# A change to a kernel

A Trainium2 kernel in raw Bass. Each change is traced through the code before it is run; then its result is given, and at the end why.

## The inputs

The reference program's inputs, by name, type and shape:

~~~text
L0_attn_x: float32 [2, 1024, 128]
L0_attn_w_qkv: float32 [384, 128]
L0_attn_w_out: float32 [128, 128]
L0_attn_b_out: float32 [128]
L0_ffn_Wg: float32 [128, 8]
L0_ffn_w1: float32 [128, 512]
L0_ffn_w2: float32 [512, 128]
L1_attn_in_proj_w: float32 [512, 128]
L1_attn_in_proj_b: float32 [512]
L1_attn_conv_w: float32 [256, 1, 4]
L1_attn_conv_b: float32 [256]
L1_attn_x_proj_w: float32 [40, 256]
L1_attn_dt_proj_w: float32 [256, 8]
L1_attn_dt_proj_b: float32 [256]
L1_attn_A_log: float32 [256, 16]
L1_attn_D_param: float32 [256]
L1_attn_out_proj_w: float32 [128, 256]
L1_attn_out_proj_b: float32 [128]
L1_ffn_w_up: float32 [512, 128]
L1_ffn_w_down: float32 [128, 512]
~~~

## The kernel

This version passes the check below. Parts that the changes do not touch are left out, as marked.

~~~python
from contextlib import ExitStack
import concourse.bass as bass
from concourse import mybir
F32 = mybir.dt.float32
BF16 = mybir.dt.bfloat16
ALU = mybir.AluOpType
ACT = mybir.ActivationFunctionType
AX = mybir.AxisListType
P = 128
CH = 512
TPC = CH // P
LN_EPS = 1e-5
# ... lines 13 to 19 stand in the diff
    T = B * L
    NT = T // P
    NC = T // CH
    TPB = L // P
    E = Wg.shape[1]
    DFF = w1.shape[1]
    KB = DFF // P
    H, HD, WIN = 16, 8, 64
    JG = 4
    HPG = H // JG
    DI = in_wT.shape[1] // 2
    HV = DI // P
    DC = conv_w.shape[1]
    NS = A_log.shape[1]
    RK = dt_wT.shape[0]
    KS3 = 3 * 2 * NS
    x_src = x_in.rearrange("b (t p) d -> p (b t) d", p=P)
    x_dst = out.rearrange("b (t p) d -> p (b t) d", p=P)
    with ExitStack() as ctx:
        def sb(name, shape, dt=F32):
            return ctx.enter_context(nc.sbuf_tensor(name, shape, dt))
        def sem(name):
            return ctx.enter_context(nc.semaphore(name))
# ... lines 43 to 46 left out
        wg = sb("wg", [P, E])
        w1s = sb("w1s", [P, DFF])
        w2s = sb("w2s", [P, KB, P])
        wup = sb("wup", [P, DFF])
        wdn = sb("wdn", [P, KB, P])
# ... lines 52 to 59 left out
        aneg = sb("aneg", [P, HV * NS])
        dpar = sb("dpar", [P, HV])
        wop = sb("wop", [P, HV, P])
        bop = sb("bop", [1, P])
        ident = sb("ident", [P, P])
        identb = sb("identb", [P, P], BF16)
        ones = sb("ones", [P, P])
        mask = sb("mask", [P, NT, P], BF16)
# ... lines 68 to 83 stand in the diff
        xn = sb("xn", [P, CH])
        xT = sb("xT", [P, CH])
        hT = sb("hT", [P, KB, CH])
        hsq = sb("hsq", [P, KB, CH])
        top = sb("top", [P, TPC, 8])
        topd = sb("topd", [P, TPC, 8])
        tope = sb("tope", [P, TPC, 8])
        gz = sb("gz", [P, 8, TPC])
        g12 = sb("g12", [P, TPC, 2])
        gn = sb("gn", [P, TPC, 2])
        gs = sb("gs", [P, TPC])
        aw = sb("aw", [P, DFF])
        asum = sb("asum", [P, 2])
        thr = sb("thr", [P, 4])
        xw = sb("xw", [P, P // 2 + P])
        qm = sb("qm", [P, HPG, P])
        kT = sb("kT", [P, P // 2 + P])
        va = sb("va", [P, 2, H, HD + 1])
# ... lines 102 to 104 left out
        rden = sb("rden", [P, H])
        cx = sb("cx", [P, H, HD])
        cxT = sb("cxT", [P, P])
        xb = sb("xb", [P, 2, HV, DC - 1 + CH])
# ... lines 109 to 115 left out
        delta = sb("delta", [P, HV, L])
        ea = sb("ea", [P, HV, L])
        eb = sb("eb", [P, HV, L])
        du = sb("du", [P, HV, L])
        dA = sb("dA", [P, HV, L])
# ... lines 121 to 127 stand in the diff
        psT, psD = bk45[:, 0:512], bk45[:, 512:1024]
# ... lines 129 to 173 stand in the diff
        dA_done = [sem(f"dA_done{h}") for h in range(HV)]
        scanned = [sem(f"scanned{h}") for h in range(HV)]
        hC_done = [sem(f"hC_done{h}") for h in range(HV)]
        reduced = [sem(f"reduced{h}") for h in range(HV)]
        def xs(tok0, n):
            return x[:, bass.ds(tok0, n)]
        def carry_wait_vector():
            nc.vector.tensor_copy(carrier[:, 0:1], half[:, 0:1])
        def carry_wait_pool():
            nc.gpsimd.tensor_tensor(carrier[:, 1:2], half[:, 0:1], half[:, 0:1], ALU.mult)
        def stepper(eng, s, base):
            count = [0]
            def link(ins):
                count[0] += 1
# ... lines 188 to 232 stand in the diff
                    last = nc.vector.max(top[:, i, :], psG[:, i * 8:(i + 1) * 8])
                link(last)
# ... lines 235 to 247 stand in the diff
                                                          scalar=gs[:, i:i + 1], in1=xs(at_, D),
# ... lines 249 to 308 stand in the diff
                pe.wait_ge(xT_s, idx)
            for i in range(TPC):
                last = nc.tensor.transpose(psT[:, i * P:(i + 1) * P], xn[:, i * P:(i + 1) * P], ident[:, :])
            last.then_inc(xpose_s, 1)
        def ffn_tensor(pe, f):
            def up(c):
                pe.wait_ge(f.xT, c + 1)
                if not f.ternary:
                    if not isinstance(c, int) or c > 0:
                        pe.wait_ge(f.topd, c + FREE)
                    for i in range(TPC):
                        last = nc.tensor.matmul(psG[:, i * 8:(i + 1) * 8], xT[:, i * P:(i + 1) * P], wg[:, :],
                                                start=True, stop=True)
                    last.then_inc(f.logit, 1)
                for k in range(KB):
                    nc.tensor.matmul(bank[k][:, :], f.w_up[:, k * P:(k + 1) * P], xT[:, :],
                                     start=True, stop=True).then_inc(f.up, 1)
            def down(c):
                if not isinstance(c, int) or c > 0:
                    pe.wait_ge(f.xupd, c + FREE)
                for k in range(KB):
                    pe.wait_ge(f.h, c * KB + k + 1)
                    for i in range(TPC):
                        last = nc.tensor.matmul(psD[:, i * P:(i + 1) * P], hT[:, k, i * P:(i + 1) * P],
                                                f.w_down[:, k, :], start=(k == 0 and i == 0), stop=(k == KB - 1),
                                                skip_group_check=True)
                last.then_inc(f.down, 1)
                if f.ternary:
                    for k in range(KB):
                        pe.wait_ge(f.hsq, c * KB + k + 1)
                        for i in range(TPC):
                            last = nc.tensor.matmul(psG[:, i:i + 1], hsq[:, k, i * P:(i + 1) * P], ones[:, 0:1],
                                                    start=(k == 0 and i == 0), stop=(k == KB - 1),
                                                    skip_group_check=True)
                    last.then_inc(f.ssq, 1)
            transposes(pe, f.xn, f.xpose, f.xT, 0)
            with pe.Fori(0, NC - 1) as c:
                up(c)
                transposes(pe, f.xn, f.xpose, f.xT, c + 1)
                down(c)
            up(NC - 1)
            down(NC - 1)
        def copy_xT(act, xpose_s, xT_s, used_s, used, idx):
# ... lines 352 to 354 left out
            nc.scalar.copy(xT[:, :], psT).then_inc(xT_s, 1)
        def ffn_scalar(act, f):
            def hidden(c):
                for k in range(KB):
                    act.wait_ge(f.up, c * KB + k + 1)
                    nc.scalar.activation(hT[:, k, :], bank[k][:, :], f.func).then_inc(f.h, 1)
# ... lines 361 to 366 stand in the diff
                copy_xT(act, f.xpose, f.xT, f.up, (c + 1) * KB, c + 1)
                if not f.ternary:
                    gate(c)
            hidden(NC - 1)
            if not f.ternary:
                gate(NC - 1)
# ... lines 373 to 377 left out
        def attn_vector(dve):
            dve.wait_ge(moe0.xupd, NC + FREE)
# ... lines 380 to 386 stand in the diff
                dve.wait_ge(at["rden"], t + 1)
                nc.vector.tensor_tensor(cx[:, :, :], psO[:, :, 0:HD],
                                        rden[:, :].rearrange("p (h o) -> p h o", o=1).to_broadcast([P, H, HD]),
                                        ALU.mult).then_inc(at["cx"], 1)
            def soften(t, j):
                s3d = bank[j][:, :].rearrange("p (a k) -> p a k", a=HPG)
                dve.wait_ge(at["s"], t * JG + j + 1)
                nc.vector.tensor_reduce(smax[:, j * HPG:(j + 1) * HPG], s3d, AX.X, ALU.max).then_inc(at["max"], 1)
# ... lines 395 to 400 left out
            def update(t):
                dve.wait_ge(at["op"], t + 1)
                nc.vector.tensor_tensor(xs(t * D, D), psP, xs(t * D, D), ALU.add).then_inc(at["xupd"], 1)
# ... lines 404 to 413 left out
            ln(0)
            over_tiles(dve, body)
# ... lines 416 to 424 stand in the diff
            psX = psD[:, 288:288 + P]
            psPT = [psT, psG]
            def xpose(t):
                pe.wait_ge(at["xn"], t + 1)
                if not isinstance(t, int) or t > 1:
                    pe.wait_ge(at["xupd"], t - 1)
                nc.tensor.transpose(psX, xn[:, 0:P], ident[:, :]).then_inc(at["xpose"], 1)
            def qkv(t):
# ... lines 433 to 507 left out
                nc.tensor.transpose(psX, cx[:, :, :].rearrange("p h e -> p (h e)"), ident[:, :]).then_inc(at["cxt"], 1)
# ... lines 509 to 517 left out
        def attn_scalar(act):
# ... lines 519 to 568 left out
            def copy_ctx(t):
                act.wait_ge(at["cxt"], t + 1)
                nc.scalar.copy(cxT[:, :], psX).then_inc(at["cxs"], 1)
# ... lines 572 to 575 left out
        CPB = L // CH
        PROJ = 2 * HV
# ... lines 578 to 584 stand in the diff
                if not isinstance(c, int) or c > 0:
                    dve.wait_ge(m1["u"], c + FREE)
                for k in range(DC):
                    for h in range(HV):
                        src = xb[:, r, h, k:k + CH]
# ... lines 590 to 604 left out
            for r in range(CPB):
                if r < CPB - 1:
                    ln(c0 + r + 1)
# ... lines 608 to 614 stand in the diff
                if not isinstance(c, int) or c > 0:
                    pe.wait_ge(m1["xb"], c * HV + FREE)
                    pe.wait_ge(m1["g"], c + FREE)
                for k in range(PROJ):
                    nc.tensor.matmul(bank[k][:, :], win[:, k * P:(k + 1) * P], xT[:, :],
                                     start=True, stop=True).then_inc(m1["proj"], 1)
# ... lines 621 to 625 left out
        def ssm1_scalar(act):
            def chunk(c, r, last):
# ... lines 628 to 639 left out
                i.then_inc(m1["g"], 1)
                if not last:
                    copy_xT(act, m1["xpose"], m1["xT"], m1["proj"], (c + 1) * PROJ, c + 1)
                act.wait_ge(m1["conv"], c + 1)
# ... lines 644 to 649 stand in the diff
                    chunk(b * CPB + r, r, False)
            for r in range(CPB):
                chunk((B - 1) * CPB + r, r, r == CPB - 1)
        def ssm2_vector(dve):
            with dve.Fori(0, B) as b:
# ... lines 655 to 668 left out
                dve.wait_ge(m2["ln"], b + 1)
                link(nc.vector.tensor_tensor(delta[:, :, :], delta[:, :, :], du[:, :, :], ALU.add))
                dve.wait_ge(m2["corr"], b + 1)
                link(nc.vector.tensor_tensor(delta[:, :, :], delta[:, :, :], eb[:, :, :], ALU.add))
                nc.vector.tensor_tensor(du[:, :, :], delta[:, :, :], u[:, :, bass.ds(b * L, L)],
# ... lines 674 to 689 stand in the diff
                        last = nc.vector.tensor_tensor(hC[:, h, r * CH:(r + 1) * CH], bank[h * CPB + r][:, :],
                                                       g[:, h, bass.ds(b * L + r * CH, CH)], ALU.mult)
                last.then_inc(m2["yg"], 1)
                dve.wait_ge(m2["op"], b + 1)
                nc.vector.tensor_tensor(xs(b * L, L), bk45[:, :], xs(b * L, L), ALU.add).then_inc(m2["xupd"], 1)
        def ssm2_pool(pool):
            with pool.Fori(0, B) as b:
                link = stepper(pool, m2["poolstep"], b)
                pool.wait_ge(m2["eb"], b + 1)
                carry_wait_pool()
# ... lines 700 to 712 stand in the diff
                pe.wait_ge(m2["xupd"], b + FREE)
                for r in range(CPB):
# ... lines 715 to 730 left out
                def spread(n):
                    k = b * NS + n
                    pe.wait_ge(m2["mul"], k * HV + FREE)
                    for r in range(CPB):
                        last = nc.tensor.matmul(bk45[:, r * CH:(r + 1) * CH], sel[:, n, :], s3[:, r * CH:(r + 1) * CH],
                                                start=True, stop=True)
                    last.then_inc(m2["B"], 1)
                    pe.wait_ge(m2["Cs"], k + FREE)
                    for r in range(CPB):
                        last = nc.tensor.matmul(bk67[:, r * CH:(r + 1) * CH], sel[:, n + NS, :],
                                                s3[:, r * CH:(r + 1) * CH], start=True, stop=True)
                    last.then_inc(m2["C"], 1)
                def reduce(n):
                    k = b * NS + n
                    for h in range(HV):
                        pe.wait_ge(hC_done[h], k + 1 + FREE)
                        for r in range(CPB):
                            last = nc.tensor.matmul(bank[h * CPB + r][:, :], ident[:, :], hC[:, h, r * CH:(r + 1) * CH],
# ... lines 749 to 757 stand in the diff
                    o = bk45[:, t * P:(t + 1) * P]
                    nc.tensor.matmul(o, ones[0:1, :], bop[0:1, :], start=True, stop=False)
                    for h in range(HV):
                        last = nc.tensor.matmul(o, hC[:, h, t * P:(t + 1) * P], wop[:, h, :],
# ... lines 762 to 767 stand in the diff
                nc.scalar.copy(xd[KS3:KS3 + RK, :], bk45[KS3:KS3 + RK, :]).then_inc(m2["xd"], 1)
                act.wait_ge(m2["dt"], b + 1)
# ... lines 770 to 774 left out
                act.wait_ge(m2["ea"], b + 1)
                nc.scalar.activation(eb[:, :, :], ea[:, :, :], ACT.Exp, scale=-1.0).then_inc(m2["eb"], 1)
# ... lines 777 to 797 stand in the diff
            (cw[:, :, :], conv_w.rearrange("(h p) k -> p h k", p=P)), (cb[:, :], conv_b),
            (wdt[KS3:KS3 + RK, :], dt_wT), (bdt[:, :], dt_b),
# ... lines 800 to 804 left out
        for r in range(3):
            loads.append((wx[:, :, r * 2 * NS:(r + 1) * 2 * NS], xpv[:, :, RK:RK + 2 * NS]))
        loads.append((wx[:, :, KS3:KS3 + RK], xpv[:, :, 0:RK]))
# ... lines 808 to 814 stand in the diff
                sp.sem_inc(s, FREE)
            for c in range(NC):
                sp.wait_ge(ter1.xupd, c + 1 + FREE)
                sp.dma_start(x_dst[:, c * TPC:(c + 1) * TPC, :],
                             x[:, c * CH:(c + 1) * CH].rearrange("p (t d) -> p t d", d=D)).then_inc(out_done, 16)
            sp.wait_ge(out_done, 16 * NC)
# ... lines 821 to 870 stand in the diff
            ssm2_pool(pool)
# ... lines 872 to 908 stand in the diff
            ssm1_vector(dve)
            ssm2_vector(dve)
# ... lines 911 to 925 stand in the diff
def kernel(**inputs):
    import numpy as _np
# ... lines 928 to 936 left out
    conv = plain("L1_attn_conv_w")
# ... lines 938 to 956 left out
~~~

## The check

Each version is built for the chip and then run in the instruction-level simulator with its race detector on. The run must end, and the outputs must be finite and agree with the reference within bounds. A version can fail by a data race, a semaphore race, a deadlock, NaN or inf, wrong values, a read of memory that it has not written, or a refusal by the build. The simulator fills memory that was never written with NaN and refuses most reads of bytes that still belong to an earlier tile.

## Change 1, to the kernel above

~~~diff
--- before.py
+++ after.py
@@ -13,7 +13,7 @@
 RMS_EPS = 1e-8
 F32_EPS = 1.1920928955078125e-07
 MASKED = -1.0e30
-FREE = 1
+FREE = 2
 def macaron_kernel(nc, x_in, w_qkvT, w_outT, b_out, Wg, w1, w2, in_wT, in_b, conv_w, conv_b,
                    xp_wT, dt_wT, dt_b, A_log, D_param, op_wT, op_b, upT, downT, out):
     B, L, D = x_in.shape
@@ -68,16 +68,15 @@
         qmask = sb("qmask", [P, HPG])
         sel = sb("sel", [KS3, 2 * NS, P], BF16)
         diagD = sb("diagD", [P, HV, P])
-        mhalf = sb("mhalf", [P, H])
         half = sb("half", [P, H])
-        mone = sb("mone", [P, H])
         lneps = sb("lneps", [P, TPC])
-        rmseps = sb("rmseps", [P, TPC])
+        zeros = sb("zeros", [P, TPC])
+        lnpow = sb("lnpow", [P, 2 * TPC])
         carrier = sb("carrier", [P, 2])
         stats = sb("stats", [P, TPC, 6])
         mv = sb("mv", [P, TPC, 2])
-        veps = sb("veps", [P, TPC])
-        rstd = sb("rstd", [P, TPC])
+        veps = sb("veps", [P, 2 * TPC])
+        powers = sb("powers", [P, 2 * TPC])
         sd = sb("sd", [P, TPC])
         rr = sb("rr", [P, TPC])
         nscale = sb("nscale", [P, TPC])
@@ -121,7 +120,7 @@
         dBu = sb("dBu", [P, HV, L])
         hst = sb("hst", [P, HV, L])
         hC = sb("hC", [P, HV, L])
-        Cs = sb("Cs", [P, L])
+        Cs = sb("Cs", [P, 2, L])
         bank = [ctx.enter_context(nc.psum_tensor(f"bank{i}", [P, 512], F32)) for i in range(4)]
         bk45 = ctx.enter_context(nc.psum_tensor("bk45", [P, 1024], F32))
         bk67 = ctx.enter_context(nc.psum_tensor("bk67", [P, 1024], F32))
@@ -129,45 +128,56 @@
         psG, psQ = bk67[:, 0:512], bk67[:, 512:1024]
         w_in = sem("w_in")
         x_inp = sem("x_inp")
+        w_moe = sem("w_moe")
         set_pool = sem("set_pool")
+        set_attn = sem("set_attn")
+        set_ssm = sem("set_ssm")
         set_pool_step = sem("set_pool_step")
         set_pe = sem("set_pe")
         set_act = sem("set_act")
         set_dve = sem("set_dve")
         set_dve_step = sem("set_dve_step")
         out_done = sem("out_done")
+        def layer_norm_semaphores(name, ternary=False):
+            return {
+                "stats": sem(name + "_stats"),
+                "ln_step": sem(name + "_lnstep"),
+                "nscale": sem(name + "_nscale") if ternary else None,
+                "veps": sem(name + "_veps"),
+                "rstd": sem(name + "_rstd"),
+                "xn": sem(name + "_xn"),
+                "xpose": sem(name + "_xpose"),
+            }
         class Ffn:
             def __init__(self, name, ternary, w_up, w_down, func):
                 self.ternary, self.w_up, self.w_down, self.func = ternary, w_up, w_down, func
-                self.stats = sem(name + "_stats")
-                self.ln_step = sem(name + "_lnstep")
-                self.rstd_step = sem(name + "_rstep")
-                self.rstd = sem(name + "_rstd")
-                self.xn = sem(name + "_xn")
-                self.xpose = sem(name + "_xpose")
+                self.ln = layer_norm_semaphores(name, ternary)
+                self.xn, self.xpose = self.ln["xn"], self.ln["xpose"]
                 self.xT = sem(name + "_xT")
                 self.up = sem(name + "_up")
                 self.h = sem(name + "_h")
-                self.logit = sem(name + "_logit")
                 self.gstep = sem(name + "_gstep")
-                self.topd = sem(name + "_topd")
-                self.tope = sem(name + "_tope")
-                self.gsum = sem(name + "_gsum")
-                self.gpstep = sem(name + "_gpstep")
-                self.scale = sem(name + "_scale")
-                self.hsq = sem(name + "_hsq")
-                self.ssq = sem(name + "_ssq")
                 self.down = sem(name + "_down")
                 self.xupd = sem(name + "_xupd")
+                if ternary:
+                    self.hsq = sem(name + "_hsq")
+                    self.ssq = sem(name + "_ssq")
+                    self.gsum = sem(name + "_gsum")
+                    self.rms = sem(name + "_rms")
+                else:
+                    self.logit = sem(name + "_logit")
+                    self.topd = sem(name + "_topd")
+                    self.tope = sem(name + "_tope")
+                    self.scale = sem(name + "_scale")
         moe0 = Ffn("moe0", False, w1s, w2s, ACT.Relu)
         moe1 = Ffn("moe1", False, w1s, w2s, ACT.Relu)
         ter0 = Ffn("ter0", True, wup, wdn, ACT.Gelu)
         ter1 = Ffn("ter1", True, wup, wdn, ACT.Gelu)
         at = {k: sem("at_" + k) for k in (
-            "stats", "ln_step", "rstd_step", "rstd", "xn", "xpose", "xw", "xsh", "qkv", "qk", "v", "s", "max", "sub",
-            "p", "pt", "pts", "pvg", "pv", "rden", "cx", "cxt", "cxs", "op", "xupd", "ksh")}
+            "xw", "xsh", "qkv", "qk", "v", "s", "max", "sub",
+            "p", "pt", "pts", "pvg", "pv", "rden", "cx", "cxt", "cxs", "op", "xupd", "ksh")} | layer_norm_semaphores("at")
         m1 = {k: sem("m1_" + k) for k in (
-            "stats", "ln_step", "rstd_step", "rstd", "xn", "xpose", "xT", "proj", "xb", "carry", "cstep", "conv", "u", "g")}
+            "xT", "proj", "xb", "cstep", "conv", "u", "g")} | layer_norm_semaphores("m1")
         m2 = {k: sem("m2_" + k) for k in (
             "xp", "s3step", "r3", "xd", "dt", "ea", "eb", "ln", "poolstep", "corr", "dstep", "delta",
             "B", "C", "Cs", "mul", "yg", "op", "xupd")}
@@ -188,45 +198,50 @@
                 ins.then_inc(s, 1)
                 eng.wait_ge(s, base + count[0])
             return link
-        LN_DVE = 1
-        LN_POOL = {False: 1, True: 6}
-        def ln_vector(dve, stats_s, step_s, rstd_s, xn_s, xpose_s, idx, tok0, nt, scale):
-            link = stepper(dve, step_s, idx * LN_DVE)
+        LN_DVE = {False: 1, True: 4}
+        def ln_stats(dve, r, idx, tok0, nt, ternary):
+            link = stepper(dve, r["ln_step"], idx * LN_DVE[ternary])
             for i in range(nt):
                 last = nc.vector.bn_stats(stats[:, i, :], xs(tok0 + i * D, D))
             link(last)
             carry_wait_vector()
             for i in range(nt):
                 last = nc.vector.bn_aggr(mv[:, i, :], stats[:, i, :])
-            last.then_inc(stats_s, 1)
-            dve.wait_ge(step_s, idx * LN_DVE + 1)
-            dve.wait_ge(rstd_s, idx + 1)
+            last.then_inc(r["stats"], 1)
+        def ln_apply(dve, r, idx, tok0, nt, ternary):
+            dve.wait_ge(r["rstd"], idx + 1)
+            scale = powers[:, 0:nt]
+            if ternary:
+                link = stepper(dve, r["ln_step"], idx * LN_DVE[ternary] + 1)
+                link(nc.vector.tensor_tensor(rr[:, 0:nt], powers[:, TPC:TPC + nt], powers[:, 0:nt], ALU.mult))
+                carry_wait_vector()
+                nc.vector.tensor_scalar(rr[:, 0:nt], rr[:, 0:nt], RMS_EPS, None, ALU.add).then_inc(r["ln_step"], 1)
+                dve.wait_ge(r["ln_step"], idx * LN_DVE[ternary] + 3)
+                nc.vector.reciprocal(sd[:, 0:nt], rr[:, 0:nt]).then_inc(r["ln_step"], 1)
+                dve.wait_ge(r["ln_step"], idx * LN_DVE[ternary] + 4)
+                scale = nscale[:, 0:nt]
+                nc.vector.tensor_tensor(scale, powers[:, 0:nt], sd[:, 0:nt], ALU.mult).then_inc(r["nscale"], 1)
+                dve.wait_ge(r["nscale"], idx + 1)
             if not isinstance(idx, int) or idx > 0:
-                dve.wait_ge(xpose_s, idx)
+                dve.wait_ge(r["xpose"], idx)
             for i in range(nt):
                 last = nc.vector.tensor_scalar(xn[:, i * D:(i + 1) * D], xs(tok0 + i * D, D), mv[:, i, 0:1],
                                                scale[:, i:i + 1], ALU.subtract, ALU.mult)
-            last.then_inc(xn_s, 1)
-        def ln_pool(pool, stats_s, step_s, rstd_s, idx, nt, ternary):
-            link = stepper(pool, step_s, idx * LN_POOL[ternary])
-            pool.wait_ge(stats_s, idx + 1)
-            link(nc.gpsimd.tensor_tensor(veps[:, 0:nt], mv[:, 0:nt, 1], lneps[:, 0:nt], ALU.add))
-            if not ternary:
-                nc.gpsimd.tensor_tensor(rstd[:, 0:nt], veps[:, 0:nt], mhalf[:, 0:nt], ALU.pow).then_inc(rstd_s, 1)
-                return
-            link(nc.gpsimd.tensor_tensor(rstd[:, 0:nt], veps[:, 0:nt], mhalf[:, 0:nt], ALU.pow))
-            link(nc.gpsimd.tensor_tensor(sd[:, 0:nt], mv[:, 0:nt, 1], half[:, 0:nt], ALU.pow))
-            link(nc.gpsimd.tensor_tensor(rr[:, 0:nt], sd[:, 0:nt], rstd[:, 0:nt], ALU.mult))
-            link(nc.gpsimd.tensor_tensor(veps[:, 0:nt], rr[:, 0:nt], rmseps[:, 0:nt], ALU.add))
-            link(nc.gpsimd.tensor_tensor(rr[:, 0:nt], veps[:, 0:nt], mone[:, 0:nt], ALU.pow))
-            nc.gpsimd.tensor_tensor(nscale[:, 0:nt], rstd[:, 0:nt], rr[:, 0:nt], ALU.mult).then_inc(rstd_s, 1)
+            last.then_inc(r["xn"], 1)
+        def ln_pool(pool, r, idx, nt, ternary):
+            pool.wait_ge(r["stats"], idx + 1)
+            last = nc.gpsimd.tensor_tensor(veps[:, 0:nt], mv[:, 0:nt, 1], lneps[:, 0:nt], ALU.add)
+            n = nt
+            if ternary:
+                last = nc.gpsimd.tensor_tensor(veps[:, TPC:2 * TPC], mv[:, :, 1], zeros[:, 0:TPC], ALU.add)
+                n = 2 * TPC
+            last.then_inc(r["veps"], 1)
+            pool.wait_ge(r["veps"], idx + 1)
+            nc.gpsimd.tensor_tensor(powers[:, 0:n], veps[:, 0:n], lnpow[:, 0:n], ALU.pow).then_inc(r["rstd"], 1)
         def ffn_vector(dve, f, before, count):
             dve.wait_ge(before, count)
-            scale = nscale if f.ternary else rstd
-            def ln(c):
-                ln_vector(dve, f.stats, f.ln_step, f.rstd, f.xn, f.xpose, c, c * CH, TPC, scale)
             def gate(c):
-                link = stepper(dve, f.gstep, c)
+                link = stepper(dve, f.gstep, c * 8)
                 dve.wait_ge(f.logit, c + 1)
                 carry_wait_vector()
                 for i in range(TPC):
@@ -235,13 +250,29 @@
                 nc.vector.tensor_tensor(topd[:, :, :], top[:, :, :], top[:, :, 0:1].to_broadcast([P, TPC, 8]),
                                         ALU.subtract).then_inc(f.topd, 1)
                 dve.wait_ge(f.tope, c + 1)
-                nc.vector.tensor_reduce(gz[:, 0, :], tope[:, :, :], AX.X, ALU.add).then_inc(f.gsum, 1)
+                link(nc.vector.tensor_reduce(gz[:, 0, :], tope[:, :, :], AX.X, ALU.add))
+                link(nc.vector.reciprocal(gz[:, 1, :], gz[:, 0, :]))
+                link(nc.vector.tensor_tensor(g12[:, :, :], tope[:, :, 0:2],
+                                             gz[:, 1, :].rearrange("p (i o) -> p i o", o=1).to_broadcast([P, TPC, 2]),
+                                             ALU.mult))
+                link(nc.vector.tensor_tensor(gz[:, 2, :], g12[:, :, 0], g12[:, :, 1], ALU.add))
+                link(nc.vector.tensor_scalar(gz[:, 3, :], gz[:, 2, :], F32_EPS, 2.0, ALU.max, ALU.mult))
+                link(nc.vector.reciprocal(gz[:, 4, :], gz[:, 3, :]))
+                link(nc.vector.tensor_tensor(gn[:, :, :], g12[:, :, :],
+                                             gz[:, 4, :].rearrange("p (i o) -> p i o", o=1).to_broadcast([P, TPC, 2]),
+                                             ALU.mult))
+                nc.vector.tensor_tensor(gs[:, :], gn[:, :, 0], gn[:, :, 1], ALU.add).then_inc(f.scale, 1)
             def rms(c):
+                link = stepper(dve, f.gstep, c * 2)
                 dve.wait_ge(f.ssq, c + 1 + FREE)
                 nc.vector.tensor_scalar(gz[:, 0, :], psG[:, 0:TPC], 1.0 / DFF, None, ALU.mult).then_inc(f.gsum, 1)
+                dve.wait_ge(f.rms, c + 1)
+                link(nc.vector.tensor_scalar(gz[:, 2, :], gz[:, 1, :], RMS_EPS, 2.0, ALU.add, ALU.mult))
+                link(nc.vector.reciprocal(gs[:, :], gz[:, 2, :]))
             def update(c):
                 dve.wait_ge(f.down, c + 1)
-                dve.wait_ge(f.scale, c + 1)
+                if not f.ternary:
+                    dve.wait_ge(f.scale, c + 1)
                 for i in range(TPC):
                     at_ = c * CH + i * D
                     last = nc.vector.scalar_tensor_tensor(out=xs(at_, D), in0=psD[:, i * D:(i + 1) * D],
@@ -249,60 +280,41 @@
                                                           op0=ALU.mult, op1=ALU.add)
                 last.then_inc(f.xupd, 1)
             side = rms if f.ternary else gate
-            ln(0)
-            with dve.Fori(0, NC - 1) as c:
-                ln(c + 1)
+            t_ = f.ternary
+            ln_stats(dve, f.ln, 0, 0, TPC, t_)
+            ln_apply(dve, f.ln, 0, 0, TPC, t_)
+            ln_stats(dve, f.ln, 1, CH, TPC, t_)
+            with dve.Fori(0, NC - 2) as c:
+                ln_apply(dve, f.ln, c + 1, c * CH + CH, TPC, t_)
+                ln_stats(dve, f.ln, c + 2, c * CH + 2 * CH, TPC, t_)
                 side(c)
                 update(c)
-            side(NC - 1)
-            update(NC - 1)
+            ln_apply(dve, f.ln, NC - 1, (NC - 1) * CH, TPC, t_)
+            for c in range(NC - 2, NC):
+                side(c)
+                update(c)
         def ffn_pool(pool, f):
-            def ln(c):
-                ln_pool(pool, f.stats, f.rstd_step, f.rstd, c, TPC, f.ternary)
-            def gate(c):
-                link = stepper(pool, f.gpstep, c * 9)
-                pool.wait_ge(f.gsum, c + 1)
-                link(nc.gpsimd.tensor_tensor(gz[:, 1, :], gz[:, 0, :], mone[:, 0:TPC], ALU.pow))
-                link(nc.gpsimd.tensor_tensor(g12[:, :, 0], tope[:, :, 0], gz[:, 1, :], ALU.mult))
-                link(nc.gpsimd.tensor_tensor(g12[:, :, 1], tope[:, :, 1], gz[:, 1, :], ALU.mult))
-                link(nc.gpsimd.tensor_tensor(gz[:, 2, :], g12[:, :, 0], g12[:, :, 1], ALU.add))
-                carry_wait_pool()
-                link(nc.gpsimd.tensor_scalar(gz[:, 3, :], gz[:, 2, :], F32_EPS, None, ALU.max))
-                link(nc.gpsimd.tensor_tensor(gz[:, 4, :], gz[:, 3, :], mone[:, 0:TPC], ALU.pow))
-                link(nc.gpsimd.tensor_tensor(gn[:, :, 0], g12[:, :, 0], gz[:, 4, :], ALU.mult))
-                link(nc.gpsimd.tensor_tensor(gn[:, :, 1], g12[:, :, 1], gz[:, 4, :], ALU.mult))
-                if not isinstance(c, int) or c > 0:
-                    pool.wait_ge(f.xupd, c + FREE)
-                link(nc.gpsimd.tensor_tensor(gz[:, 5, :], gn[:, :, 0], gn[:, :, 1], ALU.add))
-                nc.gpsimd.tensor_tensor(gs[:, :], gz[:, 5, :], half[:, 0:TPC], ALU.mult).then_inc(f.scale, 1)
             def squares(c):
                 for k in range(KB):
                     pool.wait_ge(f.h, c * KB + k + 1)
                     if not isinstance(c, int) or c > 0:
                         pool.wait_ge(f.ssq, c + FREE)
                     nc.gpsimd.tensor_tensor(hsq[:, k, :], hT[:, k, :], hT[:, k, :], ALU.mult).then_inc(f.hsq, 1)
-            def rms(c):
-                link = stepper(pool, f.gpstep, c * 3)
+            def root(c):
                 pool.wait_ge(f.gsum, c + 1)
-                link(nc.gpsimd.tensor_tensor(gz[:, 1, :], gz[:, 0, :], half[:, 0:TPC], ALU.pow))
-                link(nc.gpsimd.tensor_tensor(gz[:, 2, :], gz[:, 1, :], rmseps[:, 0:TPC], ALU.add))
-                if not isinstance(c, int) or c > 0:
-                    pool.wait_ge(f.xupd, c + FREE)
-                link(nc.gpsimd.tensor_tensor(gz[:, 3, :], gz[:, 2, :], mone[:, 0:TPC], ALU.pow))
-                nc.gpsimd.tensor_tensor(gs[:, :], gz[:, 3, :], half[:, 0:TPC], ALU.mult).then_inc(f.scale, 1)
-            ln(0)
-            with pool.Fori(0, NC - 1) as c:
-                ln(c + 1)
+                nc.gpsimd.tensor_tensor(gz[:, 1, :], gz[:, 0, :], half[:, 0:TPC], ALU.pow).then_inc(f.rms, 1)
+            ln_pool(pool, f.ln, 0, TPC, f.ternary)
+            ln_pool(pool, f.ln, 1, TPC, f.ternary)
+            with pool.Fori(0, NC - 2) as c:
                 if f.ternary:
                     squares(c)
-                    rms(c)
-                else:
-                    gate(c)
+                ln_pool(pool, f.ln, c + 2, TPC, f.ternary)
+                if f.ternary:
+                    root(c)
             if f.ternary:
-                squares(NC - 1)
-                rms(NC - 1)
-            else:
-                gate(NC - 1)
+                for c in range(NC - 2, NC):
+                    squares(c)
+                    root(c)
         def transposes(pe, xn_s, xpose_s, xT_s, idx):
             pe.wait_ge(xn_s, idx + 1)
             if not isinstance(idx, int) or idx > 0:
@@ -361,6 +373,8 @@
             def gate(c):
                 act.wait_ge(f.topd, c + 1 + FREE)
                 nc.scalar.activation(tope[:, :, :], topd[:, :, :], ACT.Exp).then_inc(f.tope, 1)
+            if f.ternary:
+                nc.scalar.preload_act_table(f.func)
             copy_xT(act, f.xpose, f.xT, f.up, 0, 0)
             with act.Fori(0, NC - 1) as c:
                 hidden(c)
@@ -380,7 +394,8 @@
             psO = psD[:, 0:H * (HD + 1)].rearrange("p (h e) -> p h e", e=HD + 1)
             psP = psD[:, 160:160 + P]
             def ln(t):
-                ln_vector(dve, at["stats"], at["ln_step"], at["rstd"], at["xn"], at["xpose"], t, t * D, 1, rstd)
+                ln_stats(dve, at, t, t * D, 1, False)
+                ln_apply(dve, at, t, t * D, 1, False)
             def context(t):
                 dve.wait_ge(at["pv"], t + 1)
                 nc.vector.reciprocal(rden[:, :], psO[:, :, HD]).then_inc(at["rden"], 1)
@@ -416,9 +431,8 @@
             context(NT - 1)
             update(NT - 1)
         def attn_pool(pool):
-            ln_pool(pool, at["stats"], at["rstd_step"], at["rstd"], 0, 1, False)
-            with pool.Fori(1, NT) as t:
-                ln_pool(pool, at["stats"], at["rstd_step"], at["rstd"], t, 1, False)
+            with pool.Fori(0, NT) as t:
+                ln_pool(pool, at, t, 1, False)
         def attn_tensor(pe):
             psO = psD[:, 0:H * (HD + 1)].rearrange("p (h e) -> p h e", e=HD + 1)
             psP = psD[:, 160:160 + P]
@@ -578,7 +592,8 @@
         def ssm1_vector(dve):
             dve.wait_ge(ter0.xupd, NC + FREE)
             def ln(c):
-                ln_vector(dve, m1["stats"], m1["ln_step"], m1["rstd"], m1["xn"], m1["xpose"], c, c * CH, TPC, rstd)
+                ln_stats(dve, m1, c, c * CH, TPC, False)
+                ln_apply(dve, m1, c, c * CH, TPC, False)
             def conv(c, r):
                 link = stepper(dve, m1["cstep"], c * (DC - 1))
                 dve.wait_ge(m1["xb"], (c + 1) * HV + FREE)
@@ -608,7 +623,7 @@
                 conv(c0 + r, r)
         def ssm1_pool(pool):
             with pool.Fori(0, NC) as c:
-                ln_pool(pool, m1["stats"], m1["rstd_step"], m1["rstd"], c, TPC, False)
+                ln_pool(pool, m1, c, TPC, False)
         def ssm1_tensor(pe):
             def proj(c):
                 pe.wait_ge(m1["xT"], c + 1)
@@ -644,6 +659,7 @@
                 for h in range(HV):
                     i = nc.scalar.activation(u[:, h, bass.ds(c * CH, CH)], cacc[:, h, :], ACT.Silu)
                 i.then_inc(m1["u"], 1)
+            nc.scalar.preload_act_table(ACT.Silu)
             copy_xT(act, m1["xpose"], m1["xT"], m1["proj"], 0, 0)
             with act.Fori(0, B - 1) as b:
                 for r in range(CPB):
@@ -674,16 +690,18 @@
                                         ALU.mult).then_inc(m2["delta"], 1)
                 dve.wait_ge(m2["delta"], b + 1)
                 carry_wait_vector()
-                with dve.Fori(0, NS) as n:
-                    k = b * NS + n
-                    dve.wait_ge(m2["B"], k + 1)
-                    for h in range(HV):
-                        nc.vector.tensor_tensor(dBu[:, h, :], bk45[:, :], du[:, h, :], ALU.mult).then_inc(m2["mul"], 1)
-                        dve.wait_ge(m2["mul"], k * HV + h + 1 + FREE)
-                        dve.wait_ge(dA_done[h], k + 1)
-                        dve.wait_ge(hC_done[h], k + FREE)
-                        nc.vector.tensor_tensor_scan(hst[:, h, :], dA[:, h, :], dBu[:, h, :], 0.0,
-                                                     ALU.mult, ALU.add).then_inc(scanned[h], 1)
+                with dve.Fori(0, NS // 2) as pair:
+                    for q in range(2):
+                        k = b * NS + pair * 2 + q
+                        dve.wait_ge(m2["B"], k + 1)
+                        for h in range(HV):
+                            nc.vector.tensor_tensor(dBu[:, h, :], bk45[:, :], du[:, h, :], ALU.mult
+                                                    ).then_inc(m2["mul"], 1)
+                            dve.wait_ge(m2["mul"], k * HV + h + 1 + FREE)
+                            dve.wait_ge(dA_done[h], k + 1)
+                            dve.wait_ge(hC_done[h], k + FREE)
+                            nc.vector.tensor_tensor_scan(hst[:, h, :], dA[:, h, :], dBu[:, h, :], 0.0,
+                                                         ALU.mult, ALU.add).then_inc(scanned[h], 1)
                 for h in range(HV):
                     dve.wait_ge(reduced[h], (b + 1) * NS + FREE)
                     for r in range(CPB):
@@ -700,13 +718,15 @@
                 link(nc.gpsimd.tensor_scalar(ea[:, :, :], eb[:, :, :], 1.0, -1.0, ALU.add, ALU.add))
                 pool.wait_ge(m2["ln"], b + 1)
                 nc.gpsimd.tensor_tensor(eb[:, :, :], eb[:, :, :], ea[:, :, :], ALU.subtract).then_inc(m2["corr"], 1)
-                with pool.Fori(0, NS) as n:
-                    k = b * NS + n
-                    pool.wait_ge(m2["Cs"], k + 1 + FREE)
-                    for h in range(HV):
-                        pool.wait_ge(scanned[h], k + 1 + FREE)
-                        pool.wait_ge(reduced[h], k + FREE)
-                        nc.gpsimd.tensor_tensor(hC[:, h, :], hst[:, h, :], Cs[:, :], ALU.mult).then_inc(hC_done[h], 1)
+                with pool.Fori(0, NS // 2) as pair:
+                    for q in range(2):
+                        k = b * NS + pair * 2 + q
+                        pool.wait_ge(m2["Cs"], k + 1 + FREE)
+                        for h in range(HV):
+                            pool.wait_ge(scanned[h], k + 1 + FREE)
+                            pool.wait_ge(reduced[h], k + FREE)
+                            nc.gpsimd.tensor_tensor(hC[:, h, :], hst[:, h, :], Cs[:, q, :], ALU.mult
+                                                    ).then_inc(hC_done[h], 1)
         def ssm2_tensor(pe):
             pe.wait_ge(m1["u"], NC + FREE)
             with pe.Fori(0, B) as b:
@@ -749,9 +769,12 @@
                                                     start=False, stop=True, skip_group_check=True)
                         last.then_inc(reduced[h], 1)
                 spread(0)
-                with pe.Fori(0, NS - 1) as n:
-                    spread(n + 1)
-                    reduce(n)
+                with pe.Fori(0, NS // 2 - 1) as pair:
+                    for q in range(2):
+                        spread(pair * 2 + q + 1)
+                        reduce(pair * 2 + q)
+                spread(NS - 1)
+                reduce(NS - 2)
                 reduce(NS - 1)
                 pe.wait_ge(m2["yg"], b + 1)
                 for t in range(TPB):
@@ -762,6 +785,7 @@
                                                 start=False, stop=(h == HV - 1))
                 last.then_inc(m2["op"], 1)
         def ssm2_scalar(act):
+            nc.scalar.preload_act_table_set("natural_log_exp_and_others")
             with act.Fori(0, B) as b:
                 act.wait_ge(m2["xp"], b + 1)
                 nc.scalar.copy(hi3[:, :], bk45[0:KS3, :])
@@ -777,21 +801,46 @@
                 act.wait_ge(m2["eb"], b + 1)
                 nc.scalar.activation(du[:, :, :], eb[:, :, :], ACT.Ln, bias=1.0).then_inc(m2["ln"], 1)
                 act.wait_ge(m2["delta"], b + 1)
-                with act.Fori(0, NS) as n:
-                    k = b * NS + n
-                    for h in range(HV):
-                        act.wait_ge(scanned[h], k + FREE)
-                        nc.scalar.activation(dA[:, h, :], delta[:, h, :], ACT.Exp,
-                                             scale=aneg[:, bass.ds(n + h * NS, 1)]).then_inc(dA_done[h], 1)
-                    act.wait_ge(m2["C"], k + 1)
-                    for h in range(HV):
-                        act.wait_ge(hC_done[h], k + FREE)
-                    nc.scalar.copy(Cs[:, :], bk67[:, :]).then_inc(m2["Cs"], 1)
+                with act.Fori(0, NS // 2) as pair:
+                    for q in range(2):
+                        n = pair * 2 + q
+                        k = b * NS + n
+                        def decay(h):
+                            act.wait_ge(scanned[h], k + FREE)
+                            nc.scalar.activation(dA[:, h, :], delta[:, h, :], ACT.Exp,
+                                                 scale=aneg[:, bass.ds(n + h * NS, 1)]).then_inc(dA_done[h], 1)
+                        decay(0)
+                        act.wait_ge(m2["C"], k + 1)
+                        for h in range(HV):
+                            act.wait_ge(hC_done[h], k - 1 + FREE)
+                        nc.scalar.copy(Cs[:, q, :], bk67[:, :]).then_inc(m2["Cs"], 1)
+                        for h in range(1, HV):
+                            decay(h)
+        def weights_vector(dve):
+            dve.wait_ge(w_in, 16 * len(loads))
+            link = stepper(dve, set_dve_step, 0)
+            nc.vector.tensor_reduce(asum[:, 0:1], wup[:, :], AX.X, ALU.add, apply_absolute_value=True)
+            link(nc.vector.tensor_reduce(asum[:, 1:2], wdn[:, :, :], AX.XY, ALU.add, apply_absolute_value=True))
+            dve.wait_ge(set_act, 1)
+            nc.vector.tensor_scalar(aneg[:, :], aneg[:, :], -1.0, None, ALU.mult)
+            for h in range(HV):
+                nc.vector.tensor_scalar(diagD[:, h, :], ident[:, :], dpar[:, h:h + 1], None, ALU.mult)
+            dve.wait_ge(set_pe, 1)
+            nc.vector.tensor_scalar(thr[:, 0:2], psG[:, 0:2], 0.5 / (DFF * D), None, ALU.mult)
+            link(nc.vector.tensor_scalar(thr[:, 2:4], psG[:, 0:2], -0.5 / (DFF * D), None, ALU.mult))
+            for i, w in enumerate((wup[:, :], wdn[:, :, :].rearrange("p k n -> p (k n)"))):
+                link(nc.vector.tensor_scalar(aw[:, :], w, thr[:, i:i + 1], None, ALU.is_gt))
+                link(nc.vector.scalar_tensor_tensor(out=w, in0=w, scalar=thr[:, 2 + i:3 + i], in1=aw[:, :],
+                                                    op0=ALU.is_lt, op1=ALU.subtract))
+                last = nc.vector.tensor_scalar(w, w, -1.0, None, ALU.mult)
+            last.then_inc(set_dve, 1)
         credited = [m1["xb"], m1["u"], m1["g"], m2["xupd"], m2["mul"], m2["Cs"]] + scanned + hC_done + reduced
         for f in (moe0, moe1, ter0, ter1):
-            credited += [f.xupd, f.ssq, f.topd]
+            credited += [f.xupd, f.ssq if f.ternary else f.topd]
+        first_loads = [
+            (wg[:, :], Wg), (w1s[:, :], w1), (w2s[:, :, :], w2.rearrange("(k p) n -> p k n", p=P)),
+        ]
         loads = [
-            (wg[:, :], Wg), (w1s[:, :], w1), (w2s[:, :, :], w2.rearrange("(k p) n -> p k n", p=P)),
             (wqkv[:, :], w_qkvT), (wo[:, :], w_outT), (bo[:, :], b_out.rearrange("(o n) -> o n", o=1)),
             (wup[:, :], upT), (wdn[:, :, :], downT.rearrange("(k p) n -> p k n", p=P)),
             (win[:, :], in_wT), (bin_[:, :], in_b),
@@ -808,7 +857,9 @@
         block = ctx.enter_context(nc.Block())
         @block.sync
         def _(sp):
-            sp.dma_start(x[:, :].rearrange("p (t d) -> p t d", d=D), x_src).then_inc(x_inp, 16)
+            for c in range(NC):
+                sp.dma_start(x[:, c * CH:(c + 1) * CH].rearrange("p (t d) -> p t d", d=D),
+                             x_src[:, c * TPC:(c + 1) * TPC, :]).then_inc(x_inp, 16)
             for dst, src in loads:
                 sp.dma_start(dst, src).then_inc(w_in, 16)
             for s in credited:
@@ -821,50 +872,43 @@
         @block.gpsimd
         def _(pool):
             link = stepper(pool, set_pool_step, 0)
-            link(nc.gpsimd.memset(mhalf[:, :], -0.5))
+            def select(t, op, fill, base, pattern, mult):
+                link(nc.gpsimd.affine_select(out=t, in_=t, compare_op=op, fill=fill, base=base, pattern=pattern,
+                                             channel_multiplier=mult))
+            link(nc.gpsimd.memset(lnpow[:, 0:TPC], -0.5))
+            link(nc.gpsimd.memset(lnpow[:, TPC:], 0.5))
             link(nc.gpsimd.memset(half[:, :], 0.5))
-            link(nc.gpsimd.memset(mone[:, :], -1.0))
             link(nc.gpsimd.memset(lneps[:, :], LN_EPS))
-            link(nc.gpsimd.memset(rmseps[:, :], RMS_EPS))
-            link(nc.gpsimd.memset(ones[:, :], 1.0))
+            link(nc.gpsimd.memset(zeros[:, :], 0.0))
             link(nc.gpsimd.memset(ident[:, :], 0.0))
+            select(ident[:, :], ALU.not_equal, 1.0, 0, [[-1, P]], 1)
+            nc.gpsimd.memset(ones[:, :], 1.0).then_inc(set_pool, 1)
+            ffn_pool(pool, moe0)
             link(nc.gpsimd.memset(identb[:, :], 0.0))
+            select(identb[:, :], ALU.not_equal, 1.0, 0, [[-1, P]], 1)
             link(nc.gpsimd.memset(qmask[:, :], HD ** -0.5))
+            for j in range(JG):
+                select(qmask[32 * j:32 * j + 32, :], ALU.is_ge, 0.0, 0, [[-HD, HPG]], 1)
+            for j in range(JG):
+                select(qmask[32 * j:32 * j + 32, :], ALU.is_ge, 0.0, HD - 1, [[HD, HPG]], -1)
             link(nc.gpsimd.memset(mask[:, :, :], 0.0))
+            for s in range(2):
+                select(mask[64 * s:64 * s + 64, :, :], ALU.is_gt, MASKED, 0, [[0, NT], [1, P]], -1)
+            for s in range(2):
+                select(mask[64 * s:64 * s + 64, :, :], ALU.is_ge, MASKED, 64, [[0, NT], [-1, P]], 1)
+            for b in range(B):
+                link(nc.gpsimd.memset(mask[0:64, b * TPB, 0:64], MASKED))
             link(nc.gpsimd.memset(xw[:, :], 0.0))
             link(nc.gpsimd.memset(kT[:, :], 0.0))
-            link(nc.gpsimd.memset(va[:, :, :, :], 1.0))
+            nc.gpsimd.memset(va[:, :, :, :], 1.0).then_inc(set_attn, 1)
+            attn_pool(pool)
             link(nc.gpsimd.memset(xb[:, :, :, :], 0.0))
             link(nc.gpsimd.memset(sel[:, :, :], 0.0))
-            link(nc.gpsimd.affine_select(out=ident[:, :], in_=ident[:, :], compare_op=ALU.not_equal, fill=1.0, base=0,
-                                    pattern=[[-1, P]], channel_multiplier=1))
-            link(nc.gpsimd.affine_select(out=identb[:, :], in_=identb[:, :], compare_op=ALU.not_equal, fill=1.0, base=0,
-                                    pattern=[[-1, P]], channel_multiplier=1))
-            for j in range(JG):
-                rows = qmask[32 * j:32 * j + 32, :]
-                link(nc.gpsimd.affine_select(out=rows, in_=rows, compare_op=ALU.is_ge, fill=0.0, base=0,
-                                        pattern=[[-HD, HPG]], channel_multiplier=1))
-            for r in range(3):
-                link(nc.gpsimd.affine_select(out=sel[:, :, :], in_=sel[:, :, :], compare_op=ALU.not_equal, fill=1.0,
-                                        base=-2 * NS * r, pattern=[[-1, 2 * NS], [0, P]], channel_multiplier=1))
-            for j in range(JG):
-                rows = qmask[32 * j:32 * j + 32, :]
-                link(nc.gpsimd.affine_select(out=rows, in_=rows, compare_op=ALU.is_ge, fill=0.0, base=HD - 1,
-                                        pattern=[[HD, HPG]], channel_multiplier=-1))
-            for s in range(2):
-                rows = mask[64 * s:64 * s + 64, :, :]
-                link(nc.gpsimd.affine_select(out=rows, in_=rows, compare_op=ALU.is_gt, fill=MASKED, base=0,
-                                        pattern=[[0, NT], [1, P]], channel_multiplier=-1))
-            for s in range(2):
-                rows = mask[64 * s:64 * s + 64, :, :]
-                link(nc.gpsimd.affine_select(out=rows, in_=rows, compare_op=ALU.is_ge, fill=MASKED, base=64,
-                                        pattern=[[0, NT], [-1, P]], channel_multiplier=1))
-            for b in range(B):
-                link(nc.gpsimd.memset(mask[0:64, b * TPB, 0:64], MASKED))
-            last = nc.gpsimd.memset(thr[:, :], 0.0)
-            last.then_inc(set_pool, 1)
-            ffn_pool(pool, moe0)
-            attn_pool(pool)
+            for r in range(2):
+                select(sel[:, :, :], ALU.not_equal, 1.0, -2 * NS * r, [[-1, 2 * NS], [0, P]], 1)
+            nc.gpsimd.affine_select(out=sel[:, :, :], in_=sel[:, :, :], compare_op=ALU.not_equal, fill=1.0,
+                                    base=-4 * NS, pattern=[[-1, 2 * NS], [0, P]],
+                                    channel_multiplier=1).then_inc(set_ssm, 1)
             ffn_pool(pool, moe1)
             ffn_pool(pool, ter0)
             ssm1_pool(pool)
@@ -872,37 +916,25 @@
             ffn_pool(pool, ter1)
         @block.scalar
         def _(act):
+            for dst, src in first_loads:
+                act.dma_start(dst, src).then_inc(w_moe, 16)
+            act.preload_act_table(ACT.Exp)
+            ffn_scalar(act, moe0)
             act.wait_ge(w_in, 16 * len(loads))
             nc.scalar.activation(aneg[:, :], alog[:, :], ACT.Exp).then_inc(set_act, 1)
-            act.wait_ge(set_pool, 1)
-            ffn_scalar(act, moe0)
+            act.wait_ge(set_attn, 1)
             attn_scalar(act)
             ffn_scalar(act, moe1)
             ffn_scalar(act, ter0)
+            act.wait_ge(set_ssm, 1)
             ssm1_scalar(act)
             ssm2_scalar(act)
             ffn_scalar(act, ter1)
         @block.vector
         def _(dve):
-            dve.wait_ge(w_in, 16 * len(loads))
             dve.wait_ge(set_pool, 1)
-            link = stepper(dve, set_dve_step, 0)
-            dve.wait_ge(set_act, 1)
-            nc.vector.tensor_scalar(aneg[:, :], aneg[:, :], -1.0, None, ALU.mult)
-            for h in range(HV):
-                nc.vector.tensor_scalar(diagD[:, h, :], ident[:, :], dpar[:, h:h + 1], None, ALU.mult)
-            nc.vector.tensor_reduce(asum[:, 0:1], wup[:, :], AX.X, ALU.add, apply_absolute_value=True)
-            link(nc.vector.tensor_reduce(asum[:, 1:2], wdn[:, :, :], AX.XY, ALU.add, apply_absolute_value=True))
-            dve.wait_ge(set_pe, 1)
-            nc.vector.tensor_scalar(thr[:, 0:2], psT[:, 0:2], 0.5 / (DFF * D), None, ALU.mult)
-            link(nc.vector.tensor_scalar(thr[:, 2:4], psT[:, 0:2], -0.5 / (DFF * D), None, ALU.mult))
-            for i, w in enumerate((wup[:, :], wdn[:, :, :].rearrange("p k n -> p (k n)"))):
-                link(nc.vector.tensor_scalar(aw[:, :], w, thr[:, i:i + 1], None, ALU.is_gt))
-                link(nc.vector.scalar_tensor_tensor(out=w, in0=w, scalar=thr[:, 2 + i:3 + i], in1=aw[:, :],
-                                                    op0=ALU.is_lt, op1=ALU.subtract))
-                last = nc.vector.tensor_scalar(w, w, -1.0, None, ALU.mult)
-            last.then_inc(set_dve, 1)
-            ffn_vector(dve, moe0, x_inp, 16)
+            ffn_vector(dve, moe0, x_inp, 16 * NC)
+            weights_vector(dve)
             attn_vector(dve)
             ffn_vector(dve, moe1, at["xupd"], NT)
             ffn_vector(dve, ter0, moe1.xupd, NC + FREE)
@@ -911,15 +943,18 @@
             ffn_vector(dve, ter1, m2["xupd"], B + FREE)
         @block.tensor
         def _(pe):
+            pe.wait_ge(w_moe, 16 * len(first_loads))
+            pe.wait_ge(set_pool, 1)
+            ffn_tensor(pe, moe0)
+            pe.wait_ge(set_dve_step, 1)
+            nc.tensor.matmul(psG[:, 0:2], ones[:, :], asum[:, :], start=True, stop=True).then_inc(set_pe, 1)
+            pe.wait_ge(set_dve, 1)
             pe.wait_ge(w_in, 16 * len(loads))
-            pe.wait_ge(set_pool, 1)
-            pe.wait_ge(set_dve_step, 1)
-            nc.tensor.matmul(psT[:, 0:2], ones[:, :], asum[:, :], start=True, stop=True).then_inc(set_pe, 1)
-            pe.wait_ge(set_dve, 1)
-            ffn_tensor(pe, moe0)
+            pe.wait_ge(set_attn, 1)
             attn_tensor(pe)
             ffn_tensor(pe, moe1)
             ffn_tensor(pe, ter0)
+            pe.wait_ge(set_ssm, 1)
             ssm1_tensor(pe)
             ssm2_tensor(pe)
             ffn_tensor(pe, ter1)
~~~

### Trace

1. The hunks in order.
- `FREE` goes from 1 to 2.
- `mhalf`, `mone`, `rmseps` and `rstd` go. `zeros`, `lnpow` and `powers` come, `veps` grows to 2·TPC, and `Cs` becomes `[P, 2, L]`.
- Semaphores are regrouped; `w_moe`, `set_attn` and `set_ssm` are new.
- The layer norm splits into `ln_stats`, `ln_apply` and a shorter `ln_pool`.
- The MoE gate moves from Pool to Vector; `rms` is shared between Vector and Pool's `root`. Vector and Pool now run statistics one chunk ahead.
- Activation tables are preloaded.
- The state loop is unrolled by two in all four engines, with the `Cs` copy moved between the decays.
- Setup is spread out: `first_loads`, `weights_vector`, x in NC DMAs, and the threshold sum in `psG` instead of `psT`.

2. Does the credit still mean "c earlier completions"? `sp.sem_inc(s, FREE)` adds 2, and the printed waits on credited names use `+ FREE`. MoE at c=0: Scalar waits `f.topd >= 3`, that is the credit 2 plus one real increment. Can three real increments arrive without the credit? Vector's `gate(0)` stops at `f.tope >= 1`, which needs that same Scalar wait, so one real increment is the most. `down(1)` waits `xupd >= 3`, and `update(1)` needs `down(1)`, so the credit is needed there too. The lowest wait, `hC_done >= k - 1 + FREE`, is 1 at k=0. Only the credit can meet it, since Pool's first `hC` needs Cs 3, which follows that copy.

3. Layer norm counts, ternary (`LN_DVE` = 4). stats(0) makes 1. apply(0) has base 1: the link makes 2, then 3 and 4 by the explicit waits. stats(1) has base 4 and makes 5, apply(1) reaches 8, stats(2) makes 9. In the loop, `ln_apply(c + 1)` precedes `ln_stats(c + 2)`, so statistics and application alternate strictly and the counts hold. The non-ternary case has one link per index.

4. Can the look-ahead overwrite `mv` or `powers` early? `ln_stats(c+2)` writes `mv` after `ln_apply(c+1)` on Vector, and that apply waited `rstd >= c+2`, by which time Pool had read `mv`. Pool rewrites `powers` only after `stats >= c+3`, incremented by a `bn_aggr` behind the apply that reads `powers`. The link on `bn_stats` holds Vector until completion before that `bn_aggr`. The Trainium skill's PSUM page states that ScalarE, VectorE and GpSimdE queues are strict FIFO. Both orders close.

5. `ln_pool`, ternary: two writes to `veps`, with only the second carrying `.then_inc(r["veps"], 1)`. Is the first visible to the `pow`? The GPSIMD page warns that consecutive Pool instructions do not synchronise different cores, yet each core keeps its own 16 partitions and its own order. The second completes on all eight cores, each having done its share of the first. The `pow` reads the same partitions after `pool.wait_ge(r["veps"], idx + 1)`. `veps[:, 0:4]` and `[:, 4:8]` are both written, and `lnpow` is -0.5 then 0.5 by the two linked memsets. Non-ternary uses n = nt only, so unwritten columns are not read. The next `veps` write waits for `stats`, which follows `rstd`.

6. Values. Ternary: std·rstd + RMS_EPS, reciprocal, times rstd, equal to the old chain. `rms`: 1/((root+eps)·2) equals the old reciprocal times 0.5. Gate: doubling `gz[:, 3, :]` halves `gn`, replacing the old multiplication of the sum by `half`. The two-operation `tensor_scalar` order matches the printed xn call.

7. Gate links per chunk: max, reduce, reciprocal, g12, gz2, gz3, gz4, gn make 8, agreeing with `c * 8`. `rms` has two, agreeing with `c * 2`. `update` dropped `f.scale` for ternary, but `gs` is written by a linked `reciprocal` on the same engine. Scalar rewrites `tope` only after the next `topd`, behind Vector's reads. Pool's dropped `xupd` wait guarded its writing of `gs`, which Vector now writes itself.

8. Deadlock in the new FFN order, ternary. Vector: stats0, apply0, stats1, then at c=0 apply1 (Pool's ln1 precedes its loop), stats2, `rms(0)`. Pool: `squares(0)` waits for h, which comes from `up(0)` and xT 1; then ln2 waits for stats 3, issued before `rms(0)`; then `root(0)`. At c=1, apply2 needs rstd 3, which Pool gave before `root(0)`. At the end, c=NC-3 does stats(NC-1); the tail applies NC-1 and does sides NC-2 and NC-1, and Pool's tail matches. No cycle appears.

9. `Cs` slots. At k=0, 1, 2 Scalar waits hC_done 1, 2, 3. At k=2 that is one completed `hC`, k=0, the last reader of slot 0. In general k-1 completions cover k-2, the slot's last reader. NS // 2 pairs per batch, with NS even, keep q = k mod 2 over batches. `hC` reads `Cs[:, q, :]` after `Cs >= k + 1 + FREE`.

10. Does moving `decay(1)` behind the copy close a loop? The copy of k needs C of k. `spread(k)` needs both muls of k-1; the h=1 mul follows scan(k-1, 0), needing only dA(k-1, 0), already issued, and hC(k-2, 0). That needs Cs of k-2 and `reduce(k-3)`, earlier on Tensor. The copy also needs hC(k-2) of every h, whose decays lie earlier on Scalar. `decay(1)` of k needs scan(k-1, 1), whose dA is earlier too. No cycle. Tensor's loop does spreads 1 to NS-2 and reduces 0 to NS-3; the printed tail does `spread(NS - 1)`, `reduce(NS - 2)`, `reduce(NS - 1)`. Every index occurs once.

11. Spread-out setup. moe0 needs `ident`, `half`: Vector and Tensor wait `set_pool`, whose memset follows the linked ones; Tensor also waits `w_moe` 48. Does Vector, which never waits `set_attn`, reach attention too early? Its `ln_apply(0)` waits at's `rstd`, which Pool produces after the `va` memset in its own order. Scalar and Tensor wait `set_attn` and `set_ssm` directly. `thr` loses its memset, but both halves are written before `is_gt` reads them.

12. `psG` for the sum: Tensor waits `set_dve_step >= 1`, which Vector raises after its last moe0 `max` of that bank. Vector's `thr` reads precede `set_dve`, which Tensor awaits before attention uses `psG`. `aneg`: Scalar's Exp, then `set_act`, then Vector's negation before `set_dve`. No two engines meet in the bank.

13. Left-out lines: whether some line still names `mone` or `m1["carry"]` is not shown. `Cs` adds 4 KiB if L is 1024, as `bk45` suggests; the total cannot be formed. The preload calls are builder methods whose tables hold values only; the Trainium skill puts exp and ln together in `natural_log_exp_and_others`.

14. Weighing: no fault stands. The riskiest new access is Scalar's write of `Cs[:, q, :]` while Pool may still read the other slot; `act.wait_ge(hC_done[h], k - 1 + FREE)` closes it, with `FREE = 2` keeping the first wait positive. Residual doubt lies in unseen lines and space. The forecast is a pass.

Verdict before the run: it passes the check (chance of passing: 83 in 100).

### Result

The version failed with a data race.

~~~text
RaceCondition: Single-core race (core 0)
WRITE(carrier) without proper synchronization with prior op WRITE(carrier) which is DVE instruction #31, but this WRITE is only synchronized with DVE instructions through #30.
Prior Instruction I-1052 : DVE TensorCopy wait:S[moe0_lnstep]>=R[DVE_tmp_1049] out=[dt.float32@carrier_set:[[2, 128], [1, 1]]] in=[dt.float32@half_set:[[16, 128], [1, 1]]] 
Current Instruction I-1058 : DVE TensorCopy wait:S[moe0_logit]>=R[DVE_tmp_988] out=[dt.float32@carrier_set:[[2, 128], [1, 1]]] in=[dt.float32@half_set:[[16, 128], [1, 1]]] 
~~~

## Trying a fix

Both carrier writes are DVE copies by `carry_wait_vector()`. The prior one, #31, waits on `moe0_lnstep`, so it stands in `ln_stats` behind the linked `bn_stats`. The current one waits on `moe0_logit`, so it stands in `gate`. The loop now runs `ln_apply(c + 1)`, `ln_stats(c + 2)`, `side(c)`. The link covers Vector only through #30, and no wait counting #31 or the later `bn_aggr` precedes the gate. The old `ln_vector` waited for `rstd_s`, which Pool raises after `stats`; the split moved that wait to `ln_apply`, now behind the gate. A repair can make Vector await `r["stats"]`, incremented by the last `bn_aggr` behind #31. The end of `ln_stats` covers every caller; `rms` writes no carrier, and the other printed uses follow a covering wait.

~~~diff
--- before.py
+++ after.py
@@ -209,4 +209,5 @@
                 last = nc.vector.bn_aggr(mv[:, i, :], stats[:, i, :])
             last.then_inc(r["stats"], 1)
+            dve.wait_ge(r["stats"], idx + 1)
         def ln_apply(dve, r, idx, tok0, nt, ternary):
             dve.wait_ge(r["rstd"], idx + 1)
~~~

`ln_stats(idx)` is the only printed incrementer of `stats`, once per index, so `idx + 1` counts the `bn_aggr` behind the first carrier write; the gate's write then follows both. The wait needs only Vector's own earlier work, so it adds no deadlock, and no increment or buffer is added. The first race stopped the run in moe0, so a later fault in attention, the state loop or unseen lines may still show. That holds the chance below certainty. Chance of passing: 80 in 100.

The patched version passed the check.

The run confirms that awaiting `stats` at the end of `ln_stats` closes the race, and that no second fault lay behind it for the check; the patched version was not run on a chip. It adds more order than needed: ternary `rms` writes no carrier, and elsewhere `ln_apply` soon waits for `rstd`. A wait for `stats` at `c + 3` before `side(c)`, in the loop of the MoE layers only, would be narrower, though untested.

## Why change 1 failed

The rule that decides the case: the check wants a second write of the same bytes on Vector ordered behind the first by a wait or an explicit drain, and queue order does not count. The message shows it: both writes are DVE instructions, and the second counts as synchronized only through #30.

Before the change `ln_vector` ran on to `dve.wait_ge(rstd_s, idx + 1)`. Pool's increment followed `stats`, which stood behind the copy, so no gate could begin before that.

A chip would not be harmed by this pair: both copies write `half`, memset to 0.5, and no printed line reads `carrier`.

The trace in hindsight. Step 4 asked whether the look-ahead endangers `mv` or `powers`, and step 7 listed the gate's links. Neither followed `carrier`. Step 4 even used the link before `bn_aggr`, and passed over the copy between the two.

The buffers examined were those carrying data. The unchanged helper `nc.vector.tensor_copy(carrier[:, 0:1], half[:, 0:1])` shows a fixed destination, and the new loop body prints `ln_stats` directly before `side(c)`. Listing Vector's waits between the two copies gives only `f.logit >= c + 1`. Its source, `up(c)`, depends on chunk c's normalisation, which precedes the statistics of chunk c+2.

Strict FIFO, cited in step 4, could not have closed this pair for the check. The Trainium skill's VectorE page likewise reports stale same-engine reads where no semaphore stands between two consecutive instructions. Step 14's "no fault stands" was therefore wrong. The counts in steps 3 and 7 recount correctly, and the patched version keeps them unchanged.

To carry over. When a function is split so that its closing wait moves later, list every write before the cut, dummy destinations of wait-carrying instructions included, and find the wait that orders each before the next read or write of the same bytes, on the same engine too.
